# A change to a kernel

A Trainium2 kernel in raw Bass. Each change is traced through the code before it is run; then its result is given, and at the end why.

## The inputs

From the reference program:

~~~python
kernel_name = 'mk_xattn_ffn_d2_seqx_r8_b511b6'
~~~

The reference program's inputs, by name, type and shape:

~~~text
x: float32 [4, 256, 128]
ctx_1024: float32 [4, 512, 128]
mask_BxSxS2_bf1: bool [4, 256, 512]
mask_Bx1xSxS2_ik1: int32 [4, 1, 256, 512]
L0_xattn_Wq: float32 [128, 128]
L0_xattn_Wkv: float32 [128, 256]
L0_xattn_Wo: float32 [128, 128]
L0_ffn_W_r: float32 [128, 128]
L0_ffn_W_k: float32 [128, 128]
L0_ffn_W_v: float32 [128, 128]
L0_ffn_mu_r: float32 [128]
L0_ffn_mu_k: float32 [128]
L1_xattn_wQ_w: float32 [128, 128]
L1_xattn_wQ_b: float32 [128]
L1_xattn_wK_w: float32 [128, 128]
L1_xattn_wK_b: float32 [128]
L1_xattn_wV_w: float32 [128, 128]
L1_xattn_wV_b: float32 [128]
L1_xattn_wO_w: float32 [128, 128]
L1_xattn_wO_b: float32 [128]
L1_ffn_router_w: float32 [8, 128]
L1_ffn_gate_w: float32 [8, 352, 128]
L1_ffn_up_w: float32 [8, 352, 128]
L1_ffn_down_w: float32 [8, 128, 352]
~~~

## The kernel

This version passes the check below. Parts that the changes do not touch are left out, as marked.

~~~python
import concourse.bass as bass
from concourse import mybir
from contextlib import ExitStack
F32 = mybir.dt.float32
BF16 = mybir.dt.bfloat16
I32 = mybir.dt.int32
U32 = mybir.dt.uint32
ALU = mybir.AluOpType
ACT = mybir.ActivationFunctionType
AX_X = mybir.AxisListType.X
P = 128
B, SQ, SK, D = 4, 256, 512, 128
QT, KT = SQ // P, SK // P
# ... lines 14 to 19 left out
GH = 4
GROUPS = H1 // GH
UNITS = B * GROUPS
MROWS = 2 * GH
R = MROWS + ROWS
E, I = 8, 352
# ... lines 26 to 40 left out
BIG = float(2 ** 32)
# ... lines 42 to 72 left out
def beside0(offsets, extra):
    out = {u: list(extra.get(u, ())) for u in range(SLOTS)}
    for name, at in offsets.items():
        for b in range(AHEAD if at < 0 else 0, B):
# ... lines 77 to 108 left out
def biased(u, j):
    return j == 2 or j == 3 and u < UNITS - 1
# ... lines 111 to 120 left out
def jobs_in_order():
# ... lines 122 to 125 left out
        jobs += [(f"{n}{b}", PLACE[n]) for n, b in EARLY0[u] if n in PLACE]
        if u < N0:
            jobs.append((f"T{u}", f"T{u % 2}"))
        jobs += [(f"{n}{b}", PLACE[n].replace("T", f"T{(u + 1) % 2}")) for n, b in LATE0[u] if n in PLACE]
        jobs += [(f"QS{n}", f"S{n % 4}") for n in range(*FIRST_Q.get(u, (0, 0)))]
# ... lines 131 to 137 stand in the diff
            if j == 3 and u >= 1:
                jobs.append((f"O{u - 1}", "M"))
            jobs += [(f"{n}{b}", MOVED.get((n, b), PLACE[n])) for n, b in BESIDE1.get((u, j), []) if n in PLACE]
    jobs.append((f"W{UNITS - 1}", "A"))
    for at in experts_parts():
        if at == LAST_TURN:
            jobs.append((f"O{UNITS - 1}", "M"))
# ... lines 145 to 153 left out
def norms_in_order():
# ... lines 155 to 157 left out
    for w in range(UNITS):
# ... lines 159 to 164 left out
def build(nc, x_d, ctxT_d, m0_d, m1_d, m1k_d, w_d, moe_d, c_d, sel_d, out_d):
    scrK = nc.dram_tensor("k_parts_dram", (B, SPLIT, P, SK), BF16, kind="Internal").ap()
    scrQ = nc.dram_tensor("q_parts_dram", (B, SPLIT, P, SQ), BF16, kind="Internal").ap()
    bins_d = [nc.dram_tensor(f"binned{ph}_dram", (n, ROW), F32, kind="Internal").ap() for ph, n in enumerate(BINS_ROWS)]
    with ExitStack() as ctx:
        def sb(name, shape, dt=F32):
            return ctx.enter_context(nc.sbuf_tensor(name, shape, dt))[:]
        def sem(name):
            return ctx.enter_context(nc.semaphore(name))
        ps = ctx.enter_context(nc.psum_tensor("banks", [P, 8, 512], F32))[:]
        PLACES = {f"S{k}": ps[:, k, :] for k in range(4)} | {f"T{k}": ps[:, 4 + k, :] for k in range(2)}
        PLACES |= {"A": ps[:, 6, :], "M": ps[:, 7, :]}
        k_raw = sb("k_region", [P, 16384])
        q_raw = sb("q_region", [P, 8192])
        p_raw = sb("p_region", [P, 8192])
# ... lines 180 to 186 stand in the diff
        lnT = sb("normed_T", [P, TOK])
        w = sb("weights", [P, WTOT])
        cst = sb("constants", [P, CTOT])
        identB = sb("ident_bf", [P, P], BF16)
        onesB = sb("ones_bf", [P, P], BF16)
        triB = sb("tri_bf", [P, P], BF16)
        binsB = sb("bins_bf", [P, 2 * QT * E], BF16)
        mixed = sb("mixed_weights", [P, 4, P])
        ln2T = sb("normed2_T", [P, SQ + 1])
        kact = sb("key_act", [P, SQ])
        gate = sb("gate", [P, QT, D])
        fq = sb("some_key", [P, 2, SQ], BF16)
        ln3T = sb("normed3_T", [P, SQ])
        q_rest = sb("q_split_rest", [P, SQ])
        q_parts = sb("q_split_parts", [P, SPLIT, SQ], BF16)
        stats = sb("ln_stats", [P, TILES, 6])
        mv = sb("ln_mean_var", [P, TILES, 2])
        rstd = sb("ln_rstd", [P, TILES])
        veps = sb("ln_var_eps", [P, TILES])
        mhalf = sb("minus_half", [P, TILES])
        omu = sb("one_minus_mu", [P, 2])
        mn0 = sb("min0", [P, N0])
        den0 = sb("sum0", [P, N0])
        rd0 = sb("inv_sum0", [P, N0])
        mx1 = sb("max1", [P, 2, QT, GH])
        nm1 = sb("neg_max1_parts", [P, 2, QT, 2, GH], BF16)
        rden = sb("inv_sum1", [P, 2, QT, GH])
        def W(name):
# ... lines 215 to 222 left out
        kst = k_raw.bitcast(BF16)
        qst = q_raw.bitcast(BF16)
        q0T = q_raw[:, 0:1024]
        m0u = q_raw[:, 1024:2048].bitcast(m0_d.dtype)
        v0 = q_raw[:, 2048:4096].rearrange("p (t c) -> p t c", t=B * KT)
# ... lines 228 to 230 left out
        m1i = k_raw[:, 8192:12288].bitcast(I32).rearrange("p (t k) -> p t k", t=TILES)
        m1ki = k_raw[:, 12288:16384].bitcast(I32).rearrange("p (b t k) -> p b t k", b=B, t=KT)
        pr0 = p_raw[:, 0:4096].rearrange("p (r k) -> p r k", r=8)
        pt0 = p_raw[:, 4096:8192].rearrange("p (r h t q) -> p r h t q", r=2, h=H0, t=KT)
        pt = p_raw.rearrange("p (r j t q) -> p r j t q", r=2, j=GH, t=KT)
        otok = c_raw[:, 0:1024].rearrange("p (t c) -> p t c", t=TILES)
        osb = c_raw[:, 1024:1536].rearrange("p (r q) -> p r q", r=2)
        blank = c_raw[:, 1536:1536 + ROW]
        n3T = m0b.bitcast(F32)[:, 0:1024]
        rt = m0b.bitcast(F32)[:, 1024:2048]
        moe_w = k_raw[:, 0:E * EXPERT]
        stage = k_raw[:, E * EXPERT:(E + STAGES) * EXPERT].rearrange("p (r n) -> p r n", r=STAGES)
# ... lines 243 to 249 left out
        hotB = rt[:, 320:352].bitcast(BF16)
        slot_u = rt[:, 640:648].bitcast(U32)
        experts = [rt[0:1, c:c + 2 * n].bitcast(I32) for c, n in zip((848, 868), MORE)]
        row_at = rt[:, 976:976 + sum(MORE)].bitcast(U32)
        slot_no = p_raw[:, 0:E * HALF]
# ... lines 255 to 262 stand in the diff
        const_bf, tri_set, ones_set, mix_done, row0_set = sem("const_bf"), sem("tri_set"), sem("ones_set"), sem("mix_done"), sem("row0_set")
        ln0_done, ln2_done, ln3_done, ln4_done = sem("ln0_done"), sem("ln2_done"), sem("ln3_done"), sem("ln4_done")
# ... lines 265 to 277 stand in the diff
        nm_hi, rd_done = sem("neg_max1_high"), sem("inv_sum1_done")
        sq_ready, sq_used = sem("score_q_ready"), sem("score_q_used")
        negmax1, max_rows = sem("negmax1"), sem("max_rows")
        st_ready, exp1 = sem("score_k_ready"), sem("exp1")
        moe_w_in, blank_set, ids_set = sem("moe_w_in"), sem("blank_set"), sem("ids_set")
        bins_blank = [sem(f"bins_blank{ph}") for ph in range(2)]
        staged = [sem(f"staged{r}") for r in range(STAGES)]
        onehot_done, slot_done, experts_done = sem("onehot_done"), sem("slot_done"), sem("experts_done")
        rows_done = sem("rows_done")
        scattered = sem("scattered")
        fixed_in = [[sem(f"{name}_fixed_in{ph}") for name in ("first", "other")] for ph in range(2)]
        more_in = [sem(f"more_in{d}") for d in range(sum(MORE))]
        slots_in, picked_set = sem("slots_in"), sem("picked_set")
        gT_ready, gT_copied = sem("gT_ready"), sem("gT_copied")
        gu_ready, eg_done, silu_done, h_done = sem("gu_ready"), sem("eg_done"), sem("silu_done"), sem("h_done")
        hT_ready, hT_copied, y_ready, y_copied = sem("hT_ready"), sem("hT_copied"), sem("y_ready"), sem("y_copied")
        out_done = [sem(f"out_done{r}") for r in range(YBUFS)]
# ... lines 295 to 302 left out
        def half(job):
            return bank(job)[:, 0:SQ]
        def claim(eng, job):
            k, before = JOBS[job]
            if before:
                eng.wait_ge(free[k], before)
# ... lines 309 to 311 left out
        def filled(ins, job):
            ins.then_inc(full[JOBS[job][0]], 1)
        def emptied(ins, job):
            ins.then_inc(free[JOBS[job][0]], 1)
        def copied(eng, job):
            k, before = JOBS[job]
            eng.wait_ge(free[k], before + 1)
        def pipeline(step, first=-2, end=STEPS + 1):
            for s in range(first, end):
                step(s, s % 2, lambda n: 0 <= n < STEPS)
        @block.sync
# ... lines 323 to 330 stand in the diff
            context(0)
            for b in range(1, B):
                sp.dma_start(row[:, QT * b:QT * (b + 1), D:2 * D], rows_of(b)).then_inc(x_in[b], 16)
# ... lines 334 to 341 stand in the diff
                sp.wait_ge(k_split, b + 1)
# ... lines 343 to 350 stand in the diff
            def query_rows(b):
                sp.dma_start(q_raw[0:MROWS, b * 2048:(b + 1) * 2048].rearrange("p (u n) -> p u n", u=2),
                             sel_d[MROWS:2 * MROWS, :].unsqueeze(1).broadcast_to([MROWS, 2, 1024])).then_inc(q_in[b], 16)
            def queries_out(b):
                sp.wait_ge(q_split, b + 1)
                sp.dma_start(scrQ[b].rearrange("j p n -> p j n"), q_parts).then_inc(q_wr, 16)
                sp.wait_ge(q_wr, 16 * (b + 1))
                for i in range(SPLIT):
# ... lines 359 to 382 stand in the diff
            query_rows(1)
            queries_out(1)
            keys_out(3)
            query_rows(2)
# ... lines 387 to 390 left out
            sp.wait_ge(st_ready, 2 * GROUPS * GH)
            sp.dma_start(moe_w[:, 0:7 * EXPERT], moe_d[:, 0:7 * EXPERT]).then_inc(moe_w_in, 16)
            sp.wait_ge(st_ready, 3 * GROUPS * GH)
# ... lines 394 to 417 left out
            arrived(sp, f"W{UNITS - 2}")
            sp.dma_start(slot_no, c_d[:, SLOTS_AT:SLOTS_AT + E * HALF]).then_inc(slots_in, 16)
            sp.wait_ge(st_ready, UNITS * GH)
# ... lines 421 to 430 left out
        def _(pool):
            g = nc.gpsimd
            def inverse_root(what, b):
                pool.wait_ge(var_ready, NORM[what, b])
                ts = slice(QT * b, QT * (b + 1))
                g.tensor_tensor(rstd[:, ts], veps[:, ts], mhalf[:, ts], ALU.pow).then_inc(rstd_ready, 1)
                kind = {"s2": "n2", "s3": "n3", "s4": "n4"}.get(what)
                if (kind, b) in SCALED_BY_POOL:
                    pool.wait_ge(rstd_ready, NORM[what, b])
                    for t in range(QT * b, QT * (b + 1)):
                        last = g.tensor_scalar(ln(t), x(t), mv[:, t, 0:1], rstd[:, t:t + 1], ALU.subtract, ALU.mult)
# ... lines 442 to 448 stand in the diff
                copied(pool, f"K{b}")
                if b >= 2:
                    pool.wait_ge(k_wr, 16 * (b - 1))
                g.tensor_copy(p[:, 0, :], f).then_inc(k_part, 1)
# ... lines 453 to 458 left out
            def output_bias(b):
# ... lines 460 to 462 left out
                g.tensor_tensor(xs, xs, W("bO").unsqueeze(1).broadcast_to([P, QT, D]), ALU.add).then_inc(xb_done, 1)
# ... lines 464 to 470 left out
            g.tensor_copy(identB, ident).then_inc(const_bf, 1)
# ... lines 472 to 495 left out
            copied(pool, f"V{B - 1}")
            g.memset(blank[:, 0:2 * D], 0.0).then_inc(blank_set, 1)
            g.memset(blank[:, 2 * D:ROW].bitcast(I32), NO_TOKEN).then_inc(blank_set, 1)
            def scatter(b):
# ... lines 500 to 502 left out
                for t in range(QT * b, QT * (b + 1)):
                    g.indirect_dma_start(bins_d[phase_of(b)], bass.IndirectOffsetOnAxis(ap=slot_u[:, t:t + 1], axis=0),
                                         row[:, t, :], None).then_inc(scattered, 16)
            def rows_in(s):
# ... lines 507 to 509 left out
                g.indirect_dma_start(gin[:, s, :], None, bins_d[ph], bass.IndirectOffsetOnAxis(ap=row_at[:, d:d + 1], axis=0))\
                    .then_inc(more_in[d], 16)
            def max_rows_to_heads(u):
                copied(pool, f"X{u}")
                first = u * GH * SQ
                src = qst[0:MROWS, first:first + SQ].unsqueeze(1).broadcast_to([MROWS, GH - 1, SQ])
                dst = qst[0:MROWS, first + SQ:first + GH * SQ].rearrange("p (j q) -> p j q", j=GH - 1)
# ... lines 517 to 526 left out
            for u in range(UNITS):
                for j in range(GH):
                    if j == 2 and u + 1 < UNITS:
# ... lines 530 to 536 left out
            def step(s, par, there):
# ... lines 538 to 544 left out
                if there(s - 1):
                    pool.wait_ge(rows_in_sem(s - 1), rows_landed(s - 1))
                    pool.wait_ge(y_copied, s)
                    g.indirect_dma_start(out_d, bass.IndirectOffsetOnAxis(ap=gin[:, s - 1, 2 * D:ROW].bitcast(U32), axis=0),
                                         yo[:, (s - 1) % YBUFS, :], None, bounds_check=TOK - 1, oob_is_err=False)\
                        .then_inc(out_done[(s - 1) % YBUFS], 16)
            pipeline(step)
        @block.scalar
# ... lines 553 to 559 stand in the diff
                job = f"{kind}{b}"
                if kind == "lnT":
                    arrived(act, job)
                    emptied(a.activation(lnT[:, tokens(b)], half(job), ACT.Copy), job)
                if kind == "q":
                    arrived(act, job)
                    emptied(a.activation(q0T[:, tokens(b)], half(job), ACT.Copy, scale=-float(D0) ** -0.5), job)
                if kind == "k0_":
                    arrived(act, job)
                    emptied(a.activation(k0T[:, b * SK:(b + 1) * SK], bank(job), ACT.Copy), job)
                if kind == "v0_":
                    arrived(act, job)
                    emptied(a.activation(v0[:, b * KT:(b + 1) * KT, :], bank(job).rearrange("p (t c) -> p t c", t=KT), ACT.Copy), job)
                if kind == "K":
# ... lines 574 to 576 left out
                    emptied(a.activation(k_rest, bank(job), ACT.Identity, bias=W("bK")), job)
                if kind == "l2T":
                    arrived(act, job)
                    act.wait_ge(row0_set, 1)
                    emptied(a.activation(ln2T[:, 1:SQ + 1], half(job), ACT.Copy), job)
                if kind == "PV":
                    arrived(act, job)
                    emptied(a.activation(lnT[:, tokens(b)], half(job), ACT.Copy), job)
                if kind == "kk":
# ... lines 586 to 588 left out
                    emptied(a.activation(kact, half(job), ACT.Relu), job)
                if kind == "rr":
                    arrived(act, job)
                    emptied(a.activation(gate, half(job).rearrange("p (t c) -> p t c", t=QT), ACT.Tanh, scale=0.5), job)
                if kind == "l3T":
                    arrived(act, job)
                    emptied(a.activation(ln3T, half(job), ACT.Copy), job)
                if kind == "oT":
                    arrived(act, job)
                    emptied(a.activation(lnT[:, tokens(b)], half(job), ACT.Copy), job)
# ... lines 599 to 605 stand in the diff
                a.activation(pr0[:, u % 8, :], pr0[:, u % 8, :], ACT.Exp, bias=mn0[:, u:u + 1], scale=-1.0,
                             accum_out=den0[:, u:u + 1]).then_inc(exp0, 1)
            def weights0_by_key(u):
                b, q, h = u // 4, u // 2 % 2, u % 2
                arrived(act, f"T{u}")
                if b >= 2:
                    arrived(act, f"PV{b - 2}")
                emptied(a.activation(pt0[:, b % 2, h, :, q * P:(q + 1) * P], bank(f"T{u}").rearrange("p (t q) -> p t q", t=KT),
                                     ACT.Copy), f"T{u}")
# ... lines 615 to 626 left out
            def minus_max_rows(u):
                arrived(act, f"X{u}")
                src = half(f"X{u}")[:, 0:P].bitcast(BF16)[0:MROWS, :]
                emptied(a.activation(qst[0:MROWS, u * GH * SQ:u * GH * SQ + SQ], src, ACT.Copy), f"X{u}")
            def copy_out(u):
                arrived(act, f"W{u}")
                if u >= 2:
                    arrived(act, f"O{u - 2}")
                emptied(a.activation(osb[:, u % 2, :], half(f"W{u}"), ACT.Copy), f"W{u}")
            def exps(u, j):
                n = 4 * u + j
                act.wait_ge(st_ready, n + 1)
                if j == 0 and u >= 2:
                    arrived(act, f"W{u - 2}")
                c = 2 * (j % 2)
                a.activation(pt[:, u % 2, j, :, :].rearrange("p (c t) q -> p c (t q)", c=2), ps[:, c:c + 2, :],
                             ACT.Exp, scale=float(D1) ** -0.5).then_inc(exp1, 1)
# ... lines 644 to 653 stand in the diff
                    act.wait_ge(h_done, n - 1)
                a.activation(eg[:, n % 2, :], ps[:, 4 - 2 * (n % 2), 0:I], ACT.Tanh, scale=0.5).then_inc(eg_done, 1)
            def turned_rows(n):
                act.wait_ge(gT_ready, n + 1)
                if n >= 2:
                    act.wait_ge(gu_ready, n - 1)
                a.activation(ginT[:, n % 2, :], ps[:, 0 if n else 4, 0:P], ACT.Copy).then_inc(gT_copied, 1)
            def turned_h(n):
# ... lines 662 to 664 left out
                for k, (c, rows) in enumerate(ITILES):
                    last = a.activation(hT[0:rows, n % 2, k * P:(k + 1) * P], ps[0:rows, 1, k * P:(k + 1) * P], ACT.Copy, scale=0.5)
# ... lines 667 to 679 left out
            for u in range(UNITS):
                for j in range(GH):
                    if (u, j) in BINS_FILLED_AT:
                        ph = BINS_FILLED_AT[u, j]
                        act.wait_ge(blank_set, 2)
                        act.dma_start(bins_d[ph].rearrange("(s p) c -> p s c", p=P),
                                      blank.unsqueeze(1).broadcast_to([P, BINS_ROWS[ph] // P, ROW])).then_inc(bins_blank[ph], 16)
# ... lines 687 to 691 left out
                    if j == 2 and u + 1 < UNITS:
# ... lines 693 to 701 left out
            copy_out(UNITS - 1)
            pipeline(step, 0)
        @block.vector
        def _(dve):
# ... lines 706 to 719 left out
            def layer_scale(what, b, done):
                dve.wait_ge(rstd_ready, NORM[NORM_OF[what], b])
                for t in range(QT * b, QT * (b + 1)):
                    last = v.tensor_scalar(ln(t), x(t), mv[:, t, 0:1], rstd[:, t:t + 1], ALU.subtract, ALU.mult)
                last.then_inc(done, 1)
            def beside(kind, b):
# ... lines 726 to 732 left out
                if kind == "mix":
                    dve.wait_ge(w_in, 16)
                    chain(v.tensor_scalar(omu[:, :], w[:, WCOL["mu_r"][0]:WCOL["mu_r"][0] + 2], -1.0, 1.0, ALU.mult, ALU.add))
                    for n, (name, mu) in enumerate((("Wk", W("mu_k")), ("Wk", omu[:, 1:2]), ("Wr", W("mu_r")), ("Wr", omu[:, 0:1]))):
                        v.tensor_scalar(mixed[:, n, :], W(name), mu, None, ALU.mult).then_inc(mix_done, 1)
                if kind == "V":
                    arrived(dve, job)
                    emptied(v.tensor_tensor(v1[:, b * KT:(b + 1) * KT, :, 0:D1],
                                            bank(job).rearrange("p (t h d) -> p t h d", t=KT, h=H1),
                                            W("bV").rearrange("p (h d) -> p h d", h=H1).unsqueeze(1).broadcast_to([P, KT, H1, D1]),
                                            ALU.add), job)
                if kind == "wo":
# ... lines 745 to 747 left out
                    for h in range(H0):
                        for q in range(QT):
                            t, u = QT * b + q, 4 * b + 2 * q + h
                            at = (QT * q + h) * D
                            ins = v.scalar_tensor_tensor(x(t), bank(job)[:, at:at + D], rd0[:, u:u + 1], x(t), ALU.mult, ALU.add)
# ... lines 753 to 755 left out
                    copied(dve, job)
                if kind == "n2" and (kind, b) not in SCALED_BY_POOL:
                    layer_scale("n2", b, ln2_done)
                if kind == "k2":
                    copied(dve, f"kk{b}")
                    v.tensor_tensor(kact, kact, kact, ALU.mult).then_inc(kact_done, 1)
                if kind == "vv":
                    copied(dve, f"rr{b}")
                    arrived(dve, job)
                    ins = v.scalar_tensor_tensor(gate, gate, 1.0, half(job).rearrange("p (t c) -> p t c", t=QT), ALU.add, ALU.mult)
                    emptied(ins, job)
                if kind == "s3":
                    copied(dve, f"vv{b}")
                    xs = row[:, QT * b:QT * (b + 1), D:2 * D]
                    chain(v.scalar_tensor_tensor(xs, gate, 0.5, xs, ALU.mult, ALU.add))
# ... lines 771 to 773 left out
                    layer_scale("n3", b, ln3_done)
                if kind == "c1":
                    dve.wait_ge(m1_in, 16)
                    v.tensor_scalar(m1b[:, ts[0]:ts[-1] + 1, :], m1i[:, ts[0]:ts[-1] + 1, :], 0.0, -BIG, ALU.is_equal, ALU.mult)\
# ... lines 778 to 784 stand in the diff
                    copied(dve, job)
                if kind == "Q":
                    arrived(dve, job)
                    ins = v.scalar_tensor_tensor(q_rest, half(job), W("bQ"), fq[:, b % 2, :], ALU.add, ALU.mult)
                    emptied(ins, job)
                    copied(dve, job)
# ... lines 791 to 797 left out
                if kind == "wO":
# ... lines 799 to 801 left out
                    ins = v.tensor_tensor(xs, xs, half(job).rearrange("p (t c) -> p t c", t=QT), ALU.add)
                    emptied(ins, job)
                    copied(dve, job)
                if kind == "n4" and (kind, b) not in SCALED_BY_POOL:
                    layer_scale("n4", b, ln4_done)
                if kind == "lg" and b < B - 1:
                    arrived(dve, job)
                    emptied(v.tensor_copy(te(0, b), bank(job)[:, 0:QT * E].rearrange("p (t e) -> p t e", e=E)), job)
                    copied(dve, job)
# ... lines 811 to 823 left out
            def one_hot(b):
                direct = b == B - 1
# ... lines 826 to 831 left out
                for t in range(QT):
                    ins = v.scalar_tensor_tensor(rank[:, t, :], lgv[:, t, :], mxl[:, t:t + 1], C("rank8")[:, 0:E], ALU.is_equal, ALU.mult)
                if direct:
                    emptied(ins, f"lg{b}")
                    copied(dve, f"lg{b}")
# ... lines 837 to 849 left out
            def places(b):
# ... lines 851 to 856 left out
                if b == PHASE_BATCHES[ph][-1]:
                    n = BIN_HALVES[ph] - 1
                    ins = v.tensor_tensor(flags[:, 0:E * n].rearrange("p (e j) -> p e j", e=E), bank(job)[:, cnt_at].unsqueeze(2).broadcast_to([P, E, n]),
# ... lines 860 to 863 left out
                if b == B - 1:
                    dve.wait_ge(slots_in, 16)
                    for t in range(QT):
                        v.tensor_scalar(picked[:, t, :], slot_no, slotf[:, t:t + 1], None, ALU.is_equal).then_inc(picked_set, 1)
# ... lines 868 to 874 left out
            def table(ph):
# ... lines 876 to 886 left out
                for r in range(2):
                    half_of = slice(HALF * r, HALF * (r + 1))
                    v.scalar_tensor_tensor(row_at[half_of, at:at + k], skipped[half_of].rearrange("p (s r) -> p s r", r=2)[:, :, r],
                                           float(HALF), C("row0")[half_of, 0:k], ALU.mult, ALU.add).then_inc(rows_done, 1)
# ... lines 891 to 916 left out
            def minus_maximum(u):
# ... lines 918 to 920 left out
                v.tensor_scalar(nm1[:, par, :, 0, :], mx1[:, par, :, :], -1.0, None, ALU.mult).then_inc(nm_hi, 1)
                dve.wait_ge(nm_hi, u + 1)
                v.scalar_tensor_tensor(nm1[:, par, :, 1, :], mx1[:, par, :, :], -1.0, nm1[:, par, :, 0, :],
                                       ALU.mult, ALU.subtract).then_inc(negmax1, 1)
            beside("s0", 0)
            dve.wait_ge(m0_in[0], 16)
# ... lines 927 to 944 left out
            def maxima(h):
# ... lines 946 to 948 left out
                for q in range(QT):
                    dve.wait_ge(sq_ready, 2 * (h - LEAD) + q + 1)
                    maximum(u, j, q, ps[:, 4 + q, :]).then_inc(sq_used, 1)
            def normalise(u):
                par, b, grp = u % 2, u // 4, u % 4
                arrived(dve, f"O{u}")
                src = half(f"O{u}").rearrange("p (q j c) -> p q j c", q=QT, j=GH)
# ... lines 956 to 958 left out
                emptied(v.tensor_tensor(dst, src[:, :, :, 0:D1], rden[:, par, :, :].unsqueeze(3).broadcast_to([P, QT, GH, D1]),
                                        ALU.mult), f"O{u}")
            copied(dve, f"QS{2 * LEAD - 2}")
            copied(dve, f"QS{2 * LEAD - 1}")
            for u in range(UNITS):
                for j in range(GH):
                    h = GH * u + j + LEAD
                    if h < GH * UNITS:
                        maxima(h)
                    if h % GH == GH - 1 and h < GH * UNITS:
# ... lines 969 to 974 left out
            normalise(UNITS - 2)
            def step(s, par, there):
                nxt = par ^ 1
                if (s, 0) == LAST_TURN:
                    normalise(UNITS - 1)
                for kind, b in BESIDE2.get((s, 0), []) + BESIDE2.get((s, 1), []):
                    beside(kind, b)
                if there(s + 1):
                    dve.wait_ge(eg_done, s + 2)
                    v.scalar_tensor_tensor(eg[:, nxt, :], eg[:, nxt, :], 1.0, ps[:, 4 - 2 * nxt, 0:I], ALU.add, ALU.mult)\
# ... lines 985 to 988 left out
                    v.tensor_tensor(hh[:, nxt, :], ps[:, 5 - 2 * nxt, 0:I], eg[:, nxt, :], ALU.mult).then_inc(h_done, 1)
                for kind, b in BESIDE2.get((s, 2), []):
                    beside(kind, b)
                if there(s - 1):
# ... lines 993 to 996 left out
                    v.tensor_tensor(yo[:, (s - 1) % YBUFS, :], ps[:, 6, 0:P], gin[:, s - 1, D:2 * D], ALU.add).then_inc(y_copied, 1)
# ... lines 998 to 1001 left out
        def _(pe):
            m = nc.tensor
            def transposes(job, src, n):
                for t in range(n):
                    last = m.transpose(bank(job)[:, t * P:(t + 1) * P], src(t), ident)
                filled(last, job)
            def by_token(job, src, weight):
                for t in range(QT):
                    last = m.matmul(bank(job)[:, t * P:(t + 1) * P], src(t), W(weight), start=True, stop=True)
                filled(last, job)
# ... lines 1012 to 1018 stand in the diff
                for t in range(KT):
                    last = m.matmul(bank(job)[:, t * P:(t + 1) * P], cx[:, t * P:(t + 1) * P], W(weight), start=True, stop=True)
                filled(last, job)
            def beside(kind, b):
# ... lines 1023 to 1025 left out
                claim(pe, job)
# ... lines 1027 to 1029 left out
                if kind == "q":
                    copied(pe, f"lnT{b}")
                    filled(m.matmul(half(job), W("Wq0"), lnT[:, b * SQ:(b + 1) * SQ], start=True, stop=True), job)
                if kind == "k0_":
                    filled(m.matmul(bank(job), W("Wk0"), context(b), start=True, stop=True), job)
                if kind == "v0_":
                    values(job, b, "Wv0")
                if kind == "K":
                    pe.wait_ge(w_in, 16)
                    filled(m.matmul(bank(job), W("wK"), context(b), start=True, stop=True), job)
                if kind == "V":
                    pe.wait_ge(w_in, 16)
                    values(job, b, "wV")
                if kind == "PV":
                    for u in range(4 * b, 4 * b + 4):
                        copied(pe, f"T{u}")
                    copied(pe, f"v0_{b}")
                    for t in range(KT):
                        for h in range(H0):
                            last = m.matmul(half(job)[D0 * h:D0 * (h + 1), :], v0[:, b * KT + t, D0 * h:D0 * (h + 1)],
                                            pt0[:, b % 2, h, t, :], start=t == 0, stop=t == KT - 1)
                    filled(last, job)
                if kind == "wo":
                    copied(pe, f"PV{b}")
                    for q in range(QT):
                        last = m.matmul(bank(job)[:, q * QT * D:(q + 1) * QT * D], lnT[:, at(b, q)], W("Wo0"), start=True, stop=True)
                    filled(last, job)
# ... lines 1057 to 1059 left out
                if kind == "kk":
                    copied(pe, f"l2T{b}")
                    pe.wait_ge(mix_done, 4)
                    pe.wait_ge(row0_set, 1)
                    m.matmul(half(job), mixed[:, 0, :], ln2T[:, 1:SQ + 1], start=True, stop=False)
                    filled(m.matmul(half(job), mixed[:, 1, :], ln2T[:, 0:SQ], start=False, stop=True), job)
                if kind == "rr":
# ... lines 1067 to 1070 left out
                    filled(last, job)
# ... lines 1072 to 1077 left out
                if kind == "fm":
                    pe.wait_ge(m1k_conv, b + 1)
                    pe.wait_ge(ones_set, 1)
                    for t in range(KT):
                        last = m.matmul(half(job), onesB, m1kb[:, b, t, :], start=t == 0, stop=t == KT - 1)
                    filled(last, job)
                if kind == "Q":
                    copied(pe, f"l3T{b}")
                    filled(m.matmul(half(job), W("wQ"), ln3T, start=True, stop=True), job)
                if kind == "oT":
                    copied(pe, f"O{4 * b + 3}")
                    transposes(job, lambda t: otok[:, QT * b + t, :], QT)
                if kind == "wO":
                    copied(pe, f"oT{b}")
# ... lines 1092 to 1095 left out
                if kind == "lg":
                    copied(pe, f"nT{b}")
                    for t in range(QT):
                        last = m.matmul(bank(job)[:, t * E:(t + 1) * E], n3T[:, at(b, t)], W("router"), start=True, stop=True)
                    filled(last, job)
                if kind == "pos":
# ... lines 1102 to 1105 left out
                    m.matmul(out, triB, hotB[:, QT * E * b:QT * E * (b + 1)], start=True, stop=False, skip_group_check=True)
                    m.matmul(out, onesB, binsB[:, QT * E * ph:QT * E * (ph + 1)], start=False, stop=False, skip_group_check=True)
                    before = range(QT * PHASE_BATCHES[ph][0], QT * b + 1)
                    for t in before:
                        n = min(QT, QT * (b + 1) - 1 - t)
                        last = m.matmul(out[:, (QT - n) * E:].rearrange("p (t e) -> p t e", e=E), onesB,
                                        hotB[:, t * E:(t + 1) * E].unsqueeze(1).broadcast_to([P, n, E]), start=False, stop=t == before[-1],
                                        skip_group_check=True)
                    if b == PHASE_BATCHES[ph][-1]:
                        tiles = range(QT * PHASE_BATCHES[ph][0], QT * (b + 1))
                        for t in tiles:
                            last = m.matmul(bank(job)[:, QT * E:QT * E + E], onesB, hotB[:, t * E:(t + 1) * E], start=t == tiles[0],
                                            stop=t == tiles[-1], skip_group_check=True)
                    filled(last, job)
            def scores0(u):
                b, q, h = u // 4, u // 2 % 2, u % 2
                job = f"S{u}"
                claim(pe, job)
                copied(pe, f"q{b}")
                copied(pe, f"k0_{b}")
                r = slice(D0 * h, D0 * (h + 1))
                filled(m.matmul(bank(job), q0T[r, at(b, q)], k0T[r, b * SK:(b + 1) * SK], start=True, stop=True), job)
            def score_q(u, j, q, out):
# ... lines 1129 to 1135 stand in the diff
            beside("lnT", 0)
            pe.wait_ge(w0_in, 16)
            beside("k0_", 0)
            beside("q", 0)
            for u in range(4):
# ... lines 1141 to 1143 left out
            for u in range(SLOTS):
# ... lines 1145 to 1148 left out
                if u < N0:
                    claim(pe, f"T{u}")
                    pe.wait_ge(exp0, u + 1)
                    transposes(f"T{u}", lambda t: pr0[:, u % 8, t * P:(t + 1) * P], KT)
                for kind, b in LATE0[u]:
                    beside(kind, b)
                for n in range(*FIRST_Q.get(u, (0, 0))):
                    if n == 0:
                        batch_in(0)
                    claim(pe, f"QS{n}")
                    filled(score_q(n // 8, n % 8 // 2, n % 2, bank(f"QS{n}")), f"QS{n}")
            def scores_q(h):
# ... lines 1161 to 1163 left out
                for q in range(QT):
# ... lines 1165 to 1167 left out
                    else:
                        copied(pe, ("K", "V")[q] + str(B - 1))
                    score_q(u, j, q, ps[:, 4 + q, :]).then_inc(sq_ready, 1)
            def scores_k(u, j):
                b, n = u // 4, 4 * u + j
                if j == 0:
                    copied(pe, f"X{u}")
                if j == 1:
                    pe.wait_ge(max_rows, u + 1)
                if u % 4 == 0 and j == 0:
                    pe.wait_ge(m1k_conv, b + 1)
                if n >= 2:
                    pe.wait_ge(exp1, n - 1)
                else:
                    for c in range(2):
                        copied(pe, f"QS{2 * LEAD - 4 + 2 * n + c}")
                first = 2 * (j % 2)
                if biased(u, j):
# ... lines 1186 to 1215 stand in the diff
                out = half(f"X{u}")[:, 0:P].bitcast(BF16)
                for q in range(QT):
                    last = m.transpose(out[0:MROWS, q * P:(q + 1) * P], nm1[:, u % 2, q, :, :].rearrange("p a j -> p (a j)"), identB)
                filled(last, f"X{u}")
            def turn_out(u):
                claim(pe, f"O{u}")
                copied(pe, f"W{u}")
# ... lines 1223 to 1239 left out
            def gate_up(n, amid=None):
# ... lines 1241 to 1247 left out
                for k in range(2):
                    first, second = (half_weights(n, r, k * I, I) for r in range(2))
                    to = 4 + k - 2 * (n % 2)
                    m.matmul(ps[0:HALF, to, 0:I], ginT[:, n % 2, 0:HALF], first, start=True, stop=True)
                    last = m.matmul(ps[HALF:P, to, 0:I], ginT[:, n % 2, HALF:P], second, start=True, stop=True)
# ... lines 1253 to 1255 left out
            def turn_rows(n):
# ... lines 1257 to 1259 left out
                out = ps[:, 0 if n else 4, 0:P]
                if ph == 1 and k < FIXED:
                    pe.wait_ge(picked_set, QT)
                    for t in range(QT):
                        last = m.matmul(out, ln(QT * (B - 1) + t), picked[:, t, k * P:(k + 1) * P], start=t == 0, stop=t == QT - 1)
# ... lines 1265 to 1268 left out
            def turn_h(n):
# ... lines 1270 to 1272 left out
                for k, (c, rows) in enumerate(ITILES):
                    last = m.transpose(ps[0:rows, 1, k * P:(k + 1) * P], hh[:, n % 2, c:c + rows], ident)
                last.then_inc(hT_ready, 1)
            def down(n):
# ... lines 1277 to 1279 left out
                for k, (_, rows) in enumerate(ITILES):
                    first, second = (half_weights(n, r, 2 * I + k * D, D) for r in range(2))
                    c = k * P + HALF
                    m.matmul(ps[0:HALF, 6, 0:P], hT[0:rows, n % 2, c - HALF:c], first[0:rows], start=k == 0, stop=k == 2)
                    last = m.matmul(ps[HALF:P, 6, 0:P], hT[0:rows, n % 2, c:c + HALF], second[0:rows], start=k == 0, stop=k == 2)
                last.then_inc(y_ready, 1)
            def step(s, par, there):
                def amid():
                    if (s, 0) == LAST_TURN:
                        turn_out(UNITS - 1)
# ... lines 1290 to 1303 left out
                for kind, b in BESIDE2.get((s, 3), []):
                    beside(kind, b)
            turn_max(0)
            for u in range(UNITS):
                for j in range(GH):
# ... lines 1309 to 1318 stand in the diff
                        turn_out(u - 1)
                    for kind, b in BESIDE1.get((u, j), []):
                        beside(kind, b)
                    if (u, j) == ROWS_TURNED_AT:
                        turn_rows(0)
                    if (u, j) == GATES_AT:
                        pe.wait_ge(moe_w_in, 32)
                        gate_up(0)
# ... lines 1327 to 1334 stand in the diff
    import concourse.bacc as bacc
    from concourse.bass_utils import run_bass_kernel_spmd
    a = {k: np.asarray(v) for k, v in inputs.items()}
    def by_dim(t):
        return t.reshape(t.shape[0], H1, D1).transpose(0, 2, 1).reshape(t.shape[0], D)
    def col(t):
        return t.reshape(D, 1)
    kv = a["L0_xattn_Wkv"]
    by_head = np.zeros((D, H0, D), np.float32)
    for h in range(H0):
        by_head[D0 * h:D0 * (h + 1), h] = a["L0_xattn_Wo"][D0 * h:D0 * (h + 1)]
    packed = {
        "Wq0": a["L0_xattn_Wq"], "Wk0": kv[:, :D], "Wv0": kv[:, D:], "Wo0": by_head.reshape(D, H0 * D),
# ... lines 1348 to 1351 left out
        "bQ": by_dim(a["L1_xattn_wQ_b"].reshape(1, D)).T, "bK": by_dim(a["L1_xattn_wK_b"].reshape(1, D)).T,
        "bV": np.broadcast_to(a["L1_xattn_wV_b"], (P, D)), "bO": np.broadcast_to(a["L1_xattn_wO_b"], (P, D)),
    }
    weights = np.concatenate([packed[n] for n, _ in W_SIZES], axis=1)
    q = np.arange(P)
    const = np.zeros((P, SLOTS_AT + E * HALF), np.float32)
    const[:, SLOTS_AT:] = (PHASE_TOK[1] * np.arange(E)[:, None] + np.arange(HALF)).reshape(-1)
    def put(name, value):
        const[:, CCOL[name][0]:CCOL[name][1]] = np.asarray(value, np.float32).reshape(-1, CCOL[name][1] - CCOL[name][0])
    e = np.arange(E)
    put("ident", np.eye(P))
    put("tri", q[:, None] < q[None, :])
    put("rank8", np.tile(E - e, QT))
    put("floor8", np.tile(0.5 * (e == E - 1), QT))
    for ph in range(2):
        put(f"thresholds{ph}", np.tile(HALF * np.arange(1, BIN_HALVES[ph]), E))
    put("upto", e[None, :] <= e[:, None])
    put("bins", [np.tile(n // P * e, QT) for n in PHASE_TOK])
    put("row0", P * np.arange(MORE[0])[None, :] + HALF + q[:, None])
    put("slot_tile", np.repeat(np.arange(2 * MORE[0]), E))
    ids = (np.arange(TILES)[None, :] * P + q[:, None]).astype(np.int32)
    const[:, CCOL["ids"][0]:CCOL["ids"][1]] = ids.view(np.float32)
    select = np.zeros((2 * MROWS, GH, SK // 2), np.uint32)
    for r in range(MROWS):
        select[r, r % GH] = 0x3F803F80
    def rows(t):
        return np.ascontiguousarray(t.reshape(TILES, P, SK).transpose(1, 0, 2)).reshape(P, TILES * SK)
    experts = np.zeros((D, E, EXPERT), np.float32)
    experts[:, :, 0:I] = a["L1_ffn_gate_w"].transpose(2, 0, 1)
    experts[:, :, I:2 * I] = a["L1_ffn_up_w"].transpose(2, 0, 1)
# ... lines 1382 to 1389 stand in the diff
        "mask0_dram": rows(a["mask_BxSxS2_bf1"].view(np.uint8)),
        "mask1_dram": rows(m1).reshape(P, TILES, SK),
        "mask1k_dram": by_key.reshape(B * KT, P, SQ).transpose(1, 0, 2),
        "weights_dram": weights,
        "experts_dram": experts.reshape(D, E * EXPERT),
        "const_dram": const,
        "select_dram": select.reshape(2 * MROWS, GH * SK // 2).view(np.float32),
    }
    arrays = {k: np.ascontiguousarray(t) for k, t in arrays.items()}
# ... lines 1399 to 1403 left out
    return r.results[0]["out_dram"].reshape(B, SQ, D)
~~~

## The check

Each version is built for the chip and then run in the instruction-level simulator with its race detector on. The run must end, and the outputs must be finite and agree with the reference within bounds. A version can fail by a data race, a semaphore race, a deadlock, NaN or inf, wrong values, a read of memory that it has not written, or a refusal by the build. The simulator fills memory that was never written with NaN and refuses most reads of bytes that still belong to an earlier tile. The race detector takes semaphore waits and drains, with what follows from them, as order. Queue order serves between TensorE's matmuls and transposes, except in the row-tile case below; on another engine it does not order a compute instruction's write after an earlier compute instruction's read, whatever the distance. It also counts as data races, when nothing orders them, two engines on one PSUM bank and 32-partition quadrant, reads included; two matmuls from different row tiles of one tiling mode into one bank and quadrant; and two Pool instructions in which different Q7 cores both read or both write the same 16 partitions, the cores being counted from each operand's start partition. A wait on an engine's compute instruction covers its earlier compute instructions. Most reads of SBUF or PSUM bytes last written under another tensor's name are refused, padding included.

## Change 1, to the kernel above

~~~diff
--- before.py
+++ after.py
@@ -131,7 +131,7 @@
     jobs.append(("X0", "M"))
     for u in range(UNITS):
         for j in range(GH):
-            if j == 0 and u >= 1:
+            if j == 1 and u >= 1:
                 jobs.append((f"W{u - 1}", "A"))
             if j == 2 and u + 1 < UNITS:
                 jobs.append((f"X{u + 1}", "M"))
@@ -180,7 +180,7 @@
         c_raw = sb("ctx_region", [P, 2048])
         m0b = sb("mask0_bias", [P, TILES * SK], BF16)
         m1b = sb("mask1_bias", [P, TILES, SK], BF16)
-        m1kb = sb("mask1_bias_by_key", [P, B, 6, SQ], BF16)
+        m1kb = sb("mask1_bias_by_key", [P, B, KT, SQ], BF16)
         v1 = sb("values1", [P, B * KT, H1, VW])
         junk = sb("scores_unused", [P, 2, SK], BF16)
         row = sb("token_rows", [P, TILES, ROW])
@@ -255,8 +255,8 @@
         picked = p_raw[:, E * HALF:(1 + QT) * E * HALF].rearrange("p (t c) -> p t c", t=QT)
         x_in = [sem(f"x_in{b}") for b in range(B)]
         ident_in, w0_in, w_in, c_in = sem("ident_in"), sem("w0_in"), sem("w_in"), sem("c_in")
-        ctx_in = [sem(f"ctx_in{b}") for b in range(B)]
-        m0_in = [sem(f"m0_in{b}") for b in range(B)]
+        ctx_in = [sem(f"ctx_in{b}") for b in range(B - 1)]
+        m0_in = [sem(f"m0_in{b}") for b in range(2)]
         m1_in, m1k_in = sem("m1_in"), sem("m1k_in")
         full = {k: sem(f"place_full_{k}") for k in PLACES}
         free = {k: sem(f"place_free_{k}") for k in PLACES}
@@ -265,13 +265,13 @@
         dve_step = sem("dve_step")
         half_set, var_ready, rstd_ready = sem("half_set"), sem("var_ready"), sem("rstd_ready")
         m0_conv, m1_conv, m1k_conv = sem("m0_conv"), sem("m1_conv"), sem("m1k_conv")
-        m1k_straight = [sem(f"m1k_straight{b}") for b in range(B)]
         bias_set = sem("bias_set")
         exp0 = sem("exp0")
         k_part, k_split, k_wr = sem("k_part"), sem("k_split"), sem("k_wr")
         q_split, q_wr = sem("q_split"), sem("q_wr")
         k_in = [sem(f"k_in{b}") for b in range(B)]
         q_in = [sem(f"q_in{b}") for b in range(B)]
+        k_ones_in = sem("k_ones_in")
         kact_done = sem("kact_done")
         xb_done = sem("xb_done")
         vones = sem("values_ones")
@@ -323,8 +323,8 @@
         def _(sp):
             def rows_of(b):
                 return x_d.rearrange("(t p) c -> p t c", p=P)[:, QT * b:QT * (b + 1), :]
-            def context(b):
-                sp.dma_start(c_raw[:, b * SK:(b + 1) * SK], ctxT_d[:, b * SK:(b + 1) * SK]).then_inc(ctx_in[b], 16)
+            def context(b, n=1):
+                sp.dma_start(c_raw[:, b * SK:(b + n) * SK], ctxT_d[:, b * SK:(b + n) * SK]).then_inc(ctx_in[b], 16)
             sp.dma_start(row[:, 0:QT, D:2 * D], rows_of(0)).then_inc(x_in[0], 16)
             sp.dma_start(ident, c_d[:, 0:C_FIRST]).then_inc(ident_in, 16)
             sp.dma_start(w[:, 0:W_FIRST], w_d[:, 0:W_FIRST]).then_inc(w0_in, 16)
@@ -334,8 +334,7 @@
             context(1)
             sp.dma_start(w[:, W_FIRST:], w_d[:, W_FIRST:]).then_inc(w_in, 16)
             sp.dma_start(cst[:, C_FIRST:], c_d[:, C_FIRST:SLOTS_AT]).then_inc(c_in, 16)
-            context(2)
-            context(3)
+            context(2, 2)
             sp.dma_start(m1ki, m1k_d).then_inc(m1k_in, 16)
             sp.dma_start(m1i, m1_d).then_inc(m1_in, 16)
             def keys_out(b):
@@ -343,8 +342,9 @@
                 sp.dma_start(scrK[b].rearrange("i p n -> p i n"), k_parts[:, b % 2, :, :]).then_inc(k_wr, 16)
             def keys_back(b):
                 sp.wait_ge(k_wr, 16 * (b + 1))
-                sp.dma_start(k_raw[0:MROWS, b * 4096:(b + 1) * 4096].rearrange("p (u n) -> p u n", u=GROUPS),
-                             sel_d[0:MROWS, :].unsqueeze(1).broadcast_to([MROWS, GROUPS, GH * SK // 2])).then_inc(k_in[b], 16)
+                if b % 2 == 0:
+                    sp.dma_start(k_raw[0:MROWS, b * 4096:(b + 2) * 4096].rearrange("p (u n) -> p u n", u=2 * GROUPS),
+                                 sel_d[0:MROWS, :].unsqueeze(1).broadcast_to([MROWS, 2 * GROUPS, GH * SK // 2])).then_inc(k_ones_in, 16)
                 sp.dma_start(kst[MROWS:R, b * H1 * SK:(b + 1) * H1 * SK],
                              scrK[b].rearrange("i (d h) n -> (i d) (h n)", h=H1).unsqueeze(1)
                              .broadcast_to([SPLIT * D1, SPLIT, H1 * SK])).then_inc(k_in[b], 16)
@@ -359,24 +359,15 @@
                     at = MROWS + i * SPLIT * D1
                     sp.dma_start(qst[at:at + SPLIT * D1, b * H1 * SQ:(b + 1) * H1 * SQ],
                                  scrQ[b].rearrange("j (d h) n -> d j (h n)", h=H1)).then_inc(q_in[b], 16)
-            def masks_straight(b):
-                sp.wait_ge(m1k_conv, b + 1)
-                for half in range(2):
-                    r, o = 64 * half, 64 * (half ^ 1)
-                    sp.dma_start(m1kb[o:o + 64, b, KT:, :], m1kb[r:r + 64, b, 0:2, :]).then_inc(m1k_straight[b], 16)
             keys_out(0)
             keys_back(0)
             keys_out(1)
             keys_back(1)
-            masks_straight(0)
-            masks_straight(1)
             arrived(sp, f"S{N0 - 1}")
             sp.wait_ge(m0_conv, TILES - QT)
             query_rows(0)
             queries_out(0)
             keys_out(2)
-            masks_straight(2)
-            masks_straight(3)
             sp.wait_ge(m1_conv, B)
             keys_back(2)
             arrived(sp, f"PV{B - 1}")
@@ -442,7 +433,7 @@
                     last.then_inc({"n2": ln2_done, "n3": ln3_done, "n4": ln4_done}[kind], 1)
             def mask0(t):
                 c = slice(t * SK, (t + 1) * SK)
-                pool.wait_ge(m0_in[t // QT], 16)
+                pool.wait_ge(m0_in[1], 16)
                 g.tensor_scalar(m0b[:, c], m0u[:, c], 1.0, -3.4e38, ALU.subtract, ALU.mult).then_inc(m0_conv, 1)
             def split_keys(b):
                 f, p = k_rest, k_parts[:, b % 2]
@@ -553,7 +544,8 @@
         def _(act):
             a = nc.scalar
             def masks_in(b):
-                act.dma_start(m0u[:, b * QT * SK:(b + 1) * QT * SK], m0_d[:, b * QT * SK:(b + 1) * QT * SK]).then_inc(m0_in[b], 16)
+                n = 1 if b == 0 else B - 1
+                act.dma_start(m0u[:, b * QT * SK:(b + n) * QT * SK], m0_d[:, b * QT * SK:(b + n) * QT * SK]).then_inc(m0_in[b], 16)
             def tokens(b):
                 return slice(b * SQ, (b + 1) * SQ)
             def beside(kind, b):
@@ -599,7 +591,7 @@
                 if kind == "nT":
                     arrived(act, job)
                     emptied(a.activation(n3T[:, tokens(b)], half(job), ACT.Copy), job)
-            for b in range(B):
+            for b in range(2):
                 masks_in(b)
             def weights0(u):
                 copied(act, f"S{u}")
@@ -644,10 +636,10 @@
             def set_bias(u, j):
                 b = u // 4
                 if u % 4 == 0:
-                    act.wait_ge(m1k_straight[b], 32)
+                    act.wait_ge(m1k_conv, b + 1)
                 act.wait_ge(exp1, 4 * u + j - 1)
                 c = 2 * (j % 2)
-                a.activation(ps[:, c:c + 2, :], m1kb[:, b, 2:6, :].rearrange("p (c t) q -> p c (t q)", c=2), ACT.Copy).then_inc(bias_set, 1)
+                a.activation(ps[:, c:c + 2, :], m1kb[:, b, :, :].rearrange("p (c t) q -> p c (t q)", c=2), ACT.Copy).then_inc(bias_set, 1)
             def gates(n):
                 act.wait_ge(gu_ready, n + 1)
                 if n >= 2:
@@ -778,7 +770,7 @@
                         .then_inc(m1_conv, 1)
                 if kind == "c1k":
                     dve.wait_ge(m1k_in, 16)
-                    v.tensor_scalar(m1kb[:, b, 0:KT, :], m1ki[:, b, :, :], 0.0, -BIG, ALU.is_equal, ALU.mult).then_inc(m1k_conv, 1)
+                    v.tensor_scalar(m1kb[:, b, :, :], m1ki[:, b, :, :], 0.0, -BIG, ALU.is_equal, ALU.mult).then_inc(m1k_conv, 1)
                 if kind == "fm":
                     arrived(dve, job)
                     emptied(v.tensor_scalar(fq[:, b % 2, :], half(job), -float(SK) * BIG, None, ALU.is_gt), job)
@@ -1012,7 +1004,7 @@
             def at(b, t):
                 return slice(b * SQ + t * P, b * SQ + (t + 1) * P)
             def context(b):
-                pe.wait_ge(ctx_in[b], 16)
+                pe.wait_ge(ctx_in[min(b, B - 2)], 16)
                 return c_raw[:, b * SK:(b + 1) * SK]
             def values(job, b, weight):
                 cx = context(b)
@@ -1129,7 +1121,8 @@
                 return m.matmul(out, qst[0:R, (u * GH + j) * SQ + q * P:(u * GH + j) * SQ + (q + 1) * P],
                                 kst[0:R, (u * GH + j) * SK:(u * GH + j + 1) * SK], start=True, stop=True)
             def batch_in(b):
-                pe.wait_ge(k_in[b], 32)
+                pe.wait_ge(k_ones_in, 16 * (b // 2 + 1))
+                pe.wait_ge(k_in[b], 16)
                 pe.wait_ge(q_in[b], 64)
             pe.wait_ge(ident_in, 16)
             pe.wait_ge(const_bf, 1)
@@ -1186,30 +1179,27 @@
                     pe.wait_ge(bias_set, 2 * u + j - 1)
                 else:
                     for c in range(2):
-                        for half in range(2):
-                            r = slice(64 * half, 64 * (half + 1))
-                            o = slice(64 * (half ^ c), 64 * ((half ^ c) + 1))
-                            m.matmul(ps[o, first + c, :], identB[r, r], m1kb[r, b, 2 - 2 * c:4 - 2 * c, :].rearrange("p t q -> p (t q)"),
-                                     start=True, stop=False, skip_group_check=True)
+                        m.matmul(ps[:, first + c, :], identB, m1kb[:, b, 2 * c:2 * c + 2, :].rearrange("p t q -> p (t q)"), start=True, stop=False,
+                                 skip_group_check=True)
+                if j == 1 and u >= 1:
+                    weigh(u - 1)
                 for c in range(2):
                     for t in range(2):
                         k = (u * GH + j) * SK + (2 * c + t) * P
                         last = m.matmul(ps[:, first + c, t * SQ:(t + 1) * SQ], kst[0:R, k:k + P],
                                         qst[0:R, (u * GH + j) * SQ:(u * GH + j + 1) * SQ], start=False, stop=True, skip_group_check=True)
                 last.then_inc(st_ready, 1)
-            def weigh(u, half_of_keys):
+            def weigh(u):
                 b = u // 4
-                if half_of_keys == 0:
-                    claim(pe, f"W{u}")
-                    pe.wait_ge(exp1, 4 * (u + 1))
-                    if u % 4 == 0:
-                        copied(pe, f"V{b}")
-                for t in range(2 * half_of_keys, 2 * half_of_keys + 2):
+                claim(pe, f"W{u}")
+                pe.wait_ge(exp1, 4 * (u + 1))
+                if u % 4 == 0:
+                    copied(pe, f"V{b}")
+                for t in range(KT):
                     for j in range(GH):
                         last = m.matmul(half(f"W{u}")[32 * j:32 * j + VW, :], v1[:, b * KT + t, u % 4 * GH + j, :], pt[:, u % 2, j, t, :],
                                         start=t == 0, stop=t == KT - 1)
-                if half_of_keys == 1:
-                    filled(last, f"W{u}")
+                filled(last, f"W{u}")
             def turn_max(u):
                 claim(pe, f"X{u}")
                 pe.wait_ge(negmax1, u + 1)
@@ -1309,10 +1299,6 @@
                     if GH * u + j + LEAD < GH * UNITS:
                         scores_q(GH * u + j + LEAD)
                     scores_k(u, j)
-                    if j == 0 and u >= 1:
-                        weigh(u - 1, 0)
-                    if j == 1 and u >= 1:
-                        weigh(u - 1, 1)
                     if j == 2 and u + 1 < UNITS:
                         turn_max(u + 1)
                     if j == 3 and u >= 1:
@@ -1327,8 +1313,7 @@
             pe.wait_ge(exp1, UNITS * GH - 1)
             turn_rows(1)
             turn_h(0)
-            weigh(UNITS - 1, 0)
-            weigh(UNITS - 1, 1)
+            weigh(UNITS - 1)
             pipeline(step, 0)
 def kernel(**inputs):
     import numpy as np
@@ -1382,8 +1367,7 @@
     for n, (at, size) in enumerate(ITILES):
         experts[0:size, :, 2 * I + n * D:2 * I + (n + 1) * D] = a["L1_ffn_down_w"][:, :, at:at + size].transpose(2, 0, 1)
     m1 = a["mask_Bx1xSxS2_ik1"].reshape(B, SQ, SK)
-    by_key = m1.transpose(0, 2, 1).reshape(B, KT, 2, P // 2, SQ)
-    by_key = np.concatenate([by_key[:, KT // 2:, ::-1], by_key[:, :KT // 2]], axis=1)
+    by_key = m1.transpose(0, 2, 1)
     arrays = {
         "x_dram": a["x"].reshape(TOK, D),
         "ctxT_dram": a["ctx_1024"].reshape(B * SK, D).T,
~~~

### Trace

1. The diff, in order.
- `jobs_in_order`: `W{u-1}` on place "A" moves from j == 0 to j == 1.
- `m1kb` shrinks from `[P, B, 6, SQ]` to `[P, B, KT, SQ]`.
- `ctx_in` has 3 entries and `m0_in` has 2. The `m1k_straight` semaphores go and `k_ones_in` comes.
- `context(2, 2)` is one DMA for batches 2 and 3.
- `keys_back`: the selector rows are written for two batches at a time on even b, counted on `k_ones_in`.
- `masks_straight` is removed, with its waits on `m1k_conv`.
- `mask0` waits for `m0_in[1]`, and `masks_in(1)` loads three batches.
- `set_bias` waits for `m1k_conv` and reads all of `m1kb[:, b]`; `c1k` writes all of it.
- PE `context` uses `min(b, B - 2)`, and `batch_in` waits on `k_ones_in` and on `k_in` at 16.
- `scores_k`: bias by one 128-row matmul per bank, with `weigh(u - 1)` between bias and scores at j == 1. `weigh` is undivided.
- Host: `by_key` is the plain transpose.

2. Context loads. `c_raw` is [P, 2048] and SK is 512. `context(2, 2)` fills columns 1024:2048 and raises `ctx_in[2]` by 16. PE asks for `ctx_in[0]`, `[1]`, `[2]`, `[2]` at b = 0..3. One DMA per semaphore; indices stay inside three entries.

3. Mask 0. `m0u` holds 4096 bytes per partition, TILES*SK = 8*512. `masks_in(0)` loads 0:1024; `masks_in(1)`, n = 3, loads 1024:4096. Would Pool read tile 0 or 1 under the wrong semaphore? SP waits `m0_conv, TILES - QT`, which is 6, and DVE itself waits `m0_in[0]`, so the first batch belongs to DVE and Pool's six tiles lie under `m0_in[1]`. The Pool calls are left out, but these counts fit.

4. Layout of the mask by key. The old host order put tiles 2,3 with halves swapped at indices 0,1, and tiles 0,1 at 2,3; copies put straight 2,3 at 4,5. Now index t is key tile t. `m1kb[:, b, 2 * c:2 * c + 2, :]` for c = 0 gives keys 0..255, for c = 1 keys 256..511. The scores use `k = (u * GH + j) * SK + (2 * c + t) * P` at columns `t * SQ`, so bias and scores agree. `set_bias` with `(c t) q` gives the same split. `fm` sums over all KT tiles, so order does not matter. The host reshape `(B * KT, P, SQ)` of (B, SK, SQ) keeps its shape.

5. The bias matmul. `identB` is [128,128] bf16 and the moving operand is 2*256 = 512 columns: one bank. `start=True` clears and sets the bits of the whole bank, and `start=False` adds. At j = 2 ACT writes banks 0,1, whose bits j = 0 left set on all quadrants, so scores add to the ACT data, as the Trainium skill says of bits that ACT does not change. No 64-row tiles remain in this sequence.

6. Readiness of `m1kb`. PE waits `m1k_conv, b + 1` at u % 4 == 0, j == 0; ACT waits the same at its first use per batch. DVE writes [:, b] in one instruction with the increment, and no DMA derives from it any more.

7. `weigh` inside `scores_k(u, 1)`. For u = 1: n = 5 needs exp1 >= 4; `weigh(0)` needs exp1 >= 4 too, so no new wait there. Its claim: could a job on A sit at (u, 0), now in front of W? Formerly W was claimed at (u, 0) and filled at (u, 1), so another A job between them on PE would have blocked for ever; the working kernel has none. PE order and job order agree at u = 1, 8 and 15. Bank 6 is distinct from banks 2,3 where the open group lies. Fill now comes before `st_ready` of (u, 1) instead of after, so `copy_out` cannot wait longer on PE order. `pt` is protected by `arrived(act, f"W{u - 2}")` in `exps`. The last call, `weigh(UNITS - 1)`, waits exp1 >= 64 and fills once.

8. Selector rows. MROWS = 8. For b = 0 the DMA covers `k_raw` columns 0:8192, eight blocks of 1024; for b = 2, 8192:16384. Is 4096:8192 in other use at `keys_back(0)`? `keys_back(1)` already overwrote it shortly after; lines 228 to 230 are left out, so other aliases cannot be read there. The named `m1i` and `m1ki` start at 8192.

9. `m1ki` lies at 12288:16384. `keys_back(2)` now writes rows 0:8 there, and `keys_back(3)` writes the rest. The removed `masks_straight(3)` held SP until m1k_conv >= 4. What remains is `sp.wait_ge(m1_conv, B)`: m1_conv is DVE's, and a wait on it covers earlier DVE work. This closes only if `c1k` of batch 3 stands before the last `c1` on DVE. The slot tables are left out. SP loads `m1ki` before `m1i`, and the old code waited m1k_conv for 2 and 3 before m1_conv, which points to `c1k` first. Open but likely closed.

10. `k_ones_in`. Two DMAs add 16 each; PE waits 16 for b = 0, 1 and 32 for b = 2, 3. The Trainium skill warns that two DMAs in flight on one semaphore can let a lower wait pass early. Does anything finish the first before the second? SP between them waits k_wr 32 and 48, `S{N0-1}`, m0_conv, q_split, q_wr, k_split 3 and m1_conv; none is raised by the first selector DMA. PE's `batch_in(0)` would order it if PE work behind those waits came after it; `FIRST_Q` and the beside tables are left out. This is a real exposure to a semaphore race: the second could raise the count beside PE's wait for 16. The first starts much earlier, so values should be right; whether it is ordered cannot be settled from printed lines.

11. `k_in[b]` now has one DMA of 16 and a wait of 16. `q_in` still totals 64: one for rows, three for SPLIT parts. Space and semaphore counts fall.

12. Weighing. Layout, bits, job order and counts close. Two places rest on hidden schedules: `k_ones_in` shared by two DMAs (semaphore race) and the `m1ki` overwrite without an m1k_conv wait (data race). Neither is shown to fail. The riskiest new access is the selector write over `m1ki`, for which `sp.wait_ge(m1_conv, B)` is the closing line if `c1k` comes first. The forecast is a pass, with a semaphore race as the main alternative.

Verdict before the run: it passes the check (chance of passing: 61 in 100).

### Result

The version failed with a semaphore race.

~~~text
SemaphoreRace: SP (I-87) increments semaphore 162:k_ones_in from 16 to 32 and is not ordered after PE (I-2598)'s wait for it >= 16, which can be met by SP (I-68) (incremented it to 16) and also by this update: on hardware the wait may pass after either.
~~~

## Trying a fix

Step 10 found this. SP I-68 is the selector DMA of `keys_back(0)`, I-87 that of `keys_back(2)`; PE I-2598 is `batch_in`'s wait for 16, at b = 0 or 1. Each of the two DMAs needs its own semaphore, so no later increment can meet the earlier wait.

~~~diff
--- before.py
+++ after.py
@@ -272,5 +272,5 @@
         k_in = [sem(f"k_in{b}") for b in range(B)]
         q_in = [sem(f"q_in{b}") for b in range(B)]
-        k_ones_in = sem("k_ones_in")
+        k_ones_in = [sem(f"k_ones_in{n}") for n in range(B // 2)]
         kact_done = sem("kact_done")
         xb_done = sem("xb_done")
@@ -345,5 +345,5 @@
                 if b % 2 == 0:
                     sp.dma_start(k_raw[0:MROWS, b * 4096:(b + 2) * 4096].rearrange("p (u n) -> p u n", u=2 * GROUPS),
-                                 sel_d[0:MROWS, :].unsqueeze(1).broadcast_to([MROWS, 2 * GROUPS, GH * SK // 2])).then_inc(k_ones_in, 16)
+                                 sel_d[0:MROWS, :].unsqueeze(1).broadcast_to([MROWS, 2 * GROUPS, GH * SK // 2])).then_inc(k_ones_in[b // 2], 16)
                 sp.dma_start(kst[MROWS:R, b * H1 * SK:(b + 1) * H1 * SK],
                              scrK[b].rearrange("i (d h) n -> (i d) (h n)", h=H1).unsqueeze(1)
@@ -1122,5 +1122,5 @@
                                 kst[0:R, (u * GH + j) * SK:(u * GH + j + 1) * SK], start=True, stop=True)
             def batch_in(b):
-                pe.wait_ge(k_ones_in, 16 * (b // 2 + 1))
+                pe.wait_ge(k_ones_in[b // 2], 16)
                 pe.wait_ge(k_in[b], 16)
                 pe.wait_ge(q_in[b], 64)
~~~

Each selector semaphore then gets one DMA and one increment of 16, and both batches of a pair wait for exactly that, so no second update can meet the wait. One semaphore more is needed, against seven removed with `m1k_straight`, `ctx_in` and `m0_in` entries. What may still show is the overwrite of `m1ki` by the second selector DMA, which is safe only if `c1k` of batch 3 precedes the last `c1`; that is likely. Chance of passing: 85 in 100.

The patched version passed the check.

The pass confirms that separate counts cure the fault; it was not run on a chip. It costs one semaphore more than change 1. "Each of the two DMAs needs its own semaphore" is too strong: SP waiting for `k_ones_in` at 16 before the second DMA would also have ordered it. The `m1ki` forecast guessed at left-out tables; no race was reported there, but the run does not show which line orders it.

## Why change 1 failed

An increment that a wait did not count is safe if ordered after that wait, or after the increments it counted; the increment of the selector DMA in `keys_back(2)`, which the wait for 16 did not count, was ordered after neither. Before, `k_in[b]` was per batch, and its wait for 32 counted both DMAs. The Trainium skill, under "DMA: Bandwidth & Descriptors", advises one semaphore per in-flight slot. Whether a chip would read stale selector rows is unclear: nothing printed shows the two in flight together.

The trace in hindsight. Step 10 found the fault and then let it go: "whether it is ordered cannot be settled from printed lines". It leaned on "values should be right", though the check fails such an unordered increment whatever the values are. It had itself noted that none of SP's waits is raised by the first selector DMA, which left only an order behind PE's wait, and no wait in its list names a `QS` job. The unprinted `FIRST_Q` and beside tables kept a doubt, but no printed line supplied that order. Step 12 then called the write over `m1ki` the riskiest new access, though it kept a semaphore race as the main alternative.

Step 10's list of SP's waits leaves out `k_split` at 2, from `keys_out(1)`.

Step 9's open point, selector rows over `m1ki`, appeared in no message. The patched version passes with no wait on `m1k_conv` at that place, so the check found the write ordered without one.

To carry over. When a change puts two DMAs on one semaphore and a waiter uses the lower count, look for a wait that holds the second DMA until the first has landed or that waiter has passed; if neither order follows from the waits, directly or through other work, expect a semaphore race even where the values would be right.
